# A change to a kernel

A Trainium2 kernel in raw Bass. Each change is traced through the code before it is run; then its result is given, and at the end why.

## The inputs

From the reference program:

~~~python
kernel_name = 'mk_gnn_preln_d2_gnn_r16_5cc7c0'
~~~

The reference program's inputs, by name, type and shape:

~~~text
x: float32 [3125, 768]
src: int32 [50000]
dst: int32 [50000]
L0_gnn_W1: float32 [768, 768]
L0_gnn_b1: float32 [768]
L0_gnn_W2: float32 [768, 768]
L0_gnn_b2: float32 [768]
L1_gnn_W_fc: float32 [64, 64]
L1_gnn_attn_l: float32 [12, 64]
L1_gnn_attn_r: float32 [12, 64]
L1_gnn_W_res: float32 [64, 64]
~~~

## The kernel

This version passes the check below. Parts that the changes do not touch are left out, as marked.

~~~python
from contextlib import ExitStack
import concourse.bass as bass
from concourse import mybir
F32 = mybir.dt.float32
BF16 = mybir.dt.bfloat16
I32 = mybir.dt.int32
ALU = mybir.AluOpType
ACT = mybir.ActivationFunctionType
ds = bass.ds
P = 128
N = 3125
D = 768
E = 50000
H = 12
DH = D // H
NT = -(-N // P)
LAST = N - (NT - 1) * P
KB = D // P
HALVES = [(0, 512), (512, D - 512)]
EPS = 1e-5
SLOPE = 0.2
BIG = 3.0e38
PH = P // 2
HSTEP = 14
# ... lines 25 to 27 left out
XG = 5
# ... lines 29 to 32 left out
CPU = 4
UC = CPU + 1
# ... lines 35 to 40 left out
QB = 6
# ... lines 42 to 44 left out
UR = QB * US * UC
GB = D // US
# ... lines 47 to 49 left out
FRONT = 2 * P
TAIL = 1024
UH = US * H
WIN = UC * P
FH = DH + 1
FROW = H * FH + H
HG = H // US
FAR = float(1 << 60)
assert N <= 1 << SHIFT and OUT > N and UR <= P and QCAP % (2 * QB) == 0 and QCAP > QMAX and QCAP * US <= 512
assert HCOLS % (2 * HSTEP) == 0 and NT % XG == 0 and E % PACK == 0 and E // PACK <= P
def gnn_kernel(nc, x, src, dst, w1t, b1, w2t, b2, wfc, wfct, attn_lt, attn_rt, wrest, out):
    ctx = ExitStack()
    def sb(stack, name, shape, dt=F32):
        return stack.enter_context(nc.sbuf_tensor(name, shape, dt))
    def pb(stack, name, cols=512, dt=F32):
        return stack.enter_context(nc.psum_tensor(name, [P, cols], dt))
    def sem(stack, name):
        return stack.enter_context(nc.semaphore(name))
    def chained(eng, s):
        n = [0]
        def link(ins):
            n[0] += 1
            ins.then_inc(s, 1)
            eng.wait_ge(s, n[0])
        return link
    with ctx:
        table1 = nc.dram_tensor("table1", (NT * P, D), F32).ap()
        table2 = nc.dram_tensor("table2", (NT * P, D), F32).ap()
        table3 = nc.dram_tensor("table3", (NT * P, FROW), F32).ap()
        turned_table = nc.dram_tensor("turned_table", (NT * P, D), F32).ap()
        packed = nc.dram_tensor("packed", (FRONT + E + TAIL,), F32).ap()
# ... lines 81 to 84 left out
        nodes = sb(ctx, "nodes", [P, NT, D])
        ident = sb(ctx, "ident", [P, P])
# ... lines 87 to 89 left out
        passed = sem(ctx, "passed")
# ... lines 91 to 93 left out
        dinv = sb(before_gat, "dinv", [P, NT])
        by_unit = ExitStack()
        units = sb(by_unit, "units", [P, QCAP, TABLE], I32)
        same = sb(by_unit, "same", [UR, QCAP // QB, P], BF16)
        NA = NT - XG
        NB = QCAP // QB
        with ExitStack() as st:
# ... lines 101 to 105 left out
            lo_iota = sb(st, "lo_iota", [P, PH, HSTEP], BF16)
            hi_iota = sb(st, "hi_iota", [P, 2 * NT, HSTEP], BF16)
            lo_hot = sb(st, "lo_hot", [P, 2, PH, HSTEP], BF16)
            hi_hot = sb(st, "hi_hot", [P, 2, 2 * NT, HSTEP], BF16)
            zeros_b = sb(st, "zeros_b", [P, P], BF16)
# ... lines 111 to 113 left out
            counts = sb(st, "counts", [P, NT])
            junk = sb(st, "junk", [P, 2, D], BF16)
            neg_mean = sb(st, "neg_mean", [P, NA])
            squares = sb(st, "squares", [P, NA])
            eps = sb(st, "eps", [P, 1])
            stats = sb(st, "stats", [P, XG, 2, 6])
            mv = sb(st, "mv", [P, XG, 2])
            std = sb(st, "std", [P, NT])
            sc = sb(st, "sc", [P, NT])
            bi = sb(st, "bi", [P, NT])
# ... lines 124 to 127 left out
            row_no = sb(st, "row_no", [UR, P])
            by_place = sb(st, "by_place", [8, QB, US, UC])
            place = sb(st, "place", [UR, 8])
            fixed_end = sb(st, "fixed_end", [UR, 1])
            of_batch = sb(st, "of_batch", [QCAP, NB, UR], BF16)
# ... lines 133 to 157 left out
            chosen = sb(st, "chosen", [UR, NB * 4, US])
            value = sb(st, "value", [UR, NB, 4])
            left = sb(st, "left", [P, QCAP, US])
            share_a = sb(st, "share_a", [P, QCAP, US])
            share_b = sb(st, "share_b", [P, QCAP, US])
            row_e = sb(st, "row_e", [UR, NB])
# ... lines 164 to 170 stand in the diff
            out_u = sb(st, "out_u", [P, 2 * QB, US, UC])
            past_x = sb(st, "past_x", [P, 2 * QB, US])
            src_x = sb(st, "src_x", [P, 2 * QB, US])
            src_h = sb(st, "src_h", [P, 2 * QB, 2])
            ab = sb(st, "ab", [UR, 2, NB])
            row_d = sb(st, "row_d", [UR, 2, P + 1], I32)
            not_same = sb(st, "not_same", [UR, 2, P])
            from_a = sb(st, "from_a", [UR, 2, P])
            to_b = sb(st, "to_b", [UR, 2, P])
            ps_h = pb(st, "ps_h")
            ps_c = pb(st, "ps_c")
            ps_r = pb(st, "ps_r")
# ... lines 183 to 189 stand in the diff
            s_pool = sem(st, "s_pool")
            s_dve = sem(st, "s_dve")
            s_lo = sem(st, "s_lo")
            s_hdone = sem(st, "s_hdone")
            s_counts = sem(st, "s_counts")
            s_stat = sem(st, "s_stat")
            s_sqrt = sem(st, "s_sqrt")
            s_var = sem(st, "s_var")
            s_scale = sem(st, "s_scale")
            s_row = sem(st, "s_row")
            s_st = sem(st, "s_st")
            u_zero = sem(st, "u_zero")
            u_const = sem(st, "u_const")
            u_loaded = sem(st, "u_loaded")
            u_packed = sem(st, "u_packed")
            u_stored = sem(st, "u_stored")
# ... lines 206 to 215 stand in the diff
            CONST = 10
            STAGES = 5
            with nc.Block() as block:
                @block.sync
                def _(eng):
# ... lines 221 to 225 left out
                    for g in range(NT // XG):
                        r0, r1 = g * XG * P, min((g + 1) * XG * P, N)
                        full = (r1 - r0) // P
                        eng.dma_start(nodes[:, g * XG:g * XG + full, :], x[r0:r0 + full * P, :].rearrange("(t p) d -> p t d", p=P)).then_inc(s_x[g], 16)
                        if r0 + full * P < r1:
                            eng.dma_start(nodes[0:r1 - r0 - full * P, g * XG + full, :], x[r0 + full * P:r1, :]).then_inc(s_x[g], 16)
                    eng.wait_ge(u_packed, 1)
                    eng.dma_start(packed[0:FRONT].rearrange("(a c) -> a c", a=1), pad[:, 0:FRONT]).then_inc(u_stored, 16)
                    eng.dma_start(packed[FRONT + E:FRONT + E + TAIL].rearrange("(a c) -> a c", a=1), pad[:, :]).then_inc(u_stored, 16)
                    eng.dma_start(packed[FRONT:FRONT + E].rearrange("(p c) -> p c", c=PACK), pack_f[:, :]).then_inc(u_stored, 16)
# ... lines 236 to 242 stand in the diff
                    by_row = same_table.rearrange("(b q) s e -> b (q s e)", q=QB).rearrange("b (r e) -> r b e", e=P)
                    with eng.Fori(0, pairs) as i:
# ... lines 245 to 252 stand in the diff
                    eng.memset(hist_dst[:, HFULL:HCOLS], -1).then_inc(s_fill, 1)
                    eng.memset(nodes[:, NT - 1, :], 0.0).then_inc(s_fill, 1)
                    eng.memset(zeros_b[:, :], 0.0).then_inc(s_fill, 1)
                    eng.memset(pad[:, :], 0.0).then_inc(s_fill, 1)
                    eng.iota(lo_iota[:, :, :], pattern=[[1, PH], [0, HSTEP]], base=0, channel_multiplier=0, allow_small_or_imprecise_dtypes=True).then_inc(s_pool, 1)
                    eng.iota(hi_iota[:, :, :], pattern=[[1, 2 * NT], [0, HSTEP]], base=0, channel_multiplier=0, allow_small_or_imprecise_dtypes=True).then_inc(s_pool, 1)
                    eng.memset(eps[:, :], EPS).then_inc(s_pool, 1)
                    eng.memset(ident[:, :], 0.0).then_inc(s_pool, 1)
                    eng.memset(tri[:, :], 1.0).then_inc(s_pool, 1)
                    eng.wait_ge(s_pool, POOL)
                    eng.affine_select(out=ident[:, :], in_=ident[:, :], compare_op=ALU.not_equal, fill=1.0, base=0,
# ... lines 264 to 290 left out
                    eng.iota(by_place[0:1, :, :, :], pattern=[[0, QB], [0, US], [P, UC]], base=FRONT - 1, channel_multiplier=0, allow_small_or_imprecise_dtypes=True).then_inc(u_zero, 1)
                    eng.wait_ge(u_zero, ZERO + 6)
                    eng.sem_inc(u_const, 2)
                    eng.wait_ge(u_stored, 48)
                    eng.wait_ge(u_step, 4)
# ... lines 296 to 308 stand in the diff
                    eng.wait_ge(s_hd, 32)
                    link(eng.tensor_single_scalar(lo_i[:, :], hist_dst[:, :], PH - 1, ALU.bitwise_and))
                    link(eng.tensor_single_scalar(hi_i[:, :], hist_dst[:, :], PH.bit_length() - 1, ALU.arith_shift_right))
                    link(eng.tensor_copy(lo[:, :], lo_i[:, :]))
                    link(eng.tensor_copy(hi[:, :], hi_i[:, :]))
                    eng.wait_ge(u_loaded, 32)
                    eng.scalar_tensor_tensor(out=pack_f[:, :], in0=pack_d[:, :], scalar=float(1 << SHIFT), in1=pack_s[:, :], op0=ALU.mult, op1=ALU.add).then_inc(u_packed, 1)
                    eng.wait_ge(s_pool, POOL)
                    with eng.Fori(0, HCOLS // HSTEP // 2) as i:
                        for par in range(2):
                            eng.wait_ge(s_hdone, i * 2 + par + 1)
# ... lines 320 to 332 stand in the diff
                    share0 = of_tile[:, 2 * US:3 * US]
                    share = of_tile[:, 3 * US:4 * US]
                    link(eng.tensor_copy(upto[:, :], ps_c[0:NT, 0:US + 1]))
                    link(eng.tensor_tensor(n_of, upto[:, 1:US + 1], upto[:, 0:US], ALU.subtract))
# ... lines 337 to 340 left out
                    link(eng.tensor_reduce(fits[:, 1:2], over_m[:, :], mybir.AxisListType.X, ALU.add))
                    link(eng.tensor_scalar(fits[:, 0:1], fits[:, 1:2], float(P), None, ALU.is_le))
                    eng.tensor_reduce(tq[:, 1:2], over[:, :], mybir.AxisListType.X, ALU.add)
                    link(eng.tensor_scalar(fits[:, 1:2], fits[:, 0:1], -1.0, 1.0, ALU.mult, ALU.add))
                    link(eng.tensor_scalar(tq[:, 1:2], tq[:, 1:2], -1.0, 0.0, ALU.add, ALU.max))
                    link(eng.tensor_scalar(tq[:, 1:2], tq[:, 1:2], fits[:, 1:2], 1.0, ALU.mult, ALU.add))
                    eng.sem_inc(u_step, 1)
                    link(eng.tensor_scalar(share, over_m[:, :], float(-PART), fits[:, 0:1], ALU.add, ALU.mult))
                    eng.memset(share0[:, 0:1], 0.0)
                    link(eng.tensor_scalar(share, share, float(PART), None, ALU.add))
                    for s in range(1, US):
                        link(eng.tensor_tensor(share0[:, s:s + 1], share0[:, s - 1:s], share[:, s - 1:s], ALU.add))
                    eng.wait_ge(u_pe, 3)
                    link(eng.tensor_copy(base[:, :], ps_c[0:NT, 8:10]))
                    link(eng.tensor_tensor(qend[:, :], base[:, 1:2], tq[:, 1:2], ALU.add))
                    eng.sem_inc(u_step, 1)
                    eng.tensor_scalar(of_tile[:, 0:US], upto[:, 0:US], base[:, 0:1], None, ALU.add)
                    eng.tensor_copy(of_tile[:, 4 * US:4 * US + 1], base[:, 1:2])
                    link(eng.tensor_scalar(past[:, :], quad_no[:, :], qend[:, 0:1], None, ALU.is_lt))
                    link(eng.scalar_tensor_tensor(out=owner[:, :], in0=quad_no[:, :], scalar=base[:, 1:2], in1=past[:, :], op0=ALU.is_ge, op1=ALU.mult))
# ... lines 361 to 364 left out
                    link(eng.tensor_scalar(pairs_i[:, 1:2], qptr[:, NT:NT + 1], float(2 * QB + 1), float(-(-(1 << 16) // (2 * QB))), ALU.add, ALU.mult))
# ... lines 366 to 369 left out
                    link(eng.tensor_copy(of_quad[:, :], ps_h[0:QCAP, 64:64 + 4 * US + 1]))
                    link(eng.tensor_scalar(behind[:, :], of_quad[:, 4 * US:4 * US + 1], -float(CAP), quad_first[:, 0:1], ALU.mult, ALU.add))
                    eng.tensor_scalar(rest[:, :], of_quad[:, US:2 * US], behind[:, 0:1], None, ALU.subtract)
                    link(eng.tensor_scalar(first_i[:, :], of_quad[:, 0:US], behind[:, 0:1], float(E + 1), ALU.add, ALU.min))
# ... lines 374 to 379 left out
                    link(eng.tensor_tensor(parts[:, 3, :], extra[:, :], of_quad[:, 2 * US:3 * US], ALU.add))
                    eng.sem_inc(u_step, 1)
                    of_place = ident[0:QCAP, 0:QCAP].unsqueeze(2).to_broadcast([QCAP, QCAP, US])
                    eng.tensor_tensor(wide[:, :, :], of_place, rest[:, :].unsqueeze(1).to_broadcast([QCAP, QCAP, US]), ALU.mult)
                    eng.wait_ge(u_pe, 6)
                    link(eng.tensor_tensor(chosen[:, :, :], ps_r[0:UR, 0:NB * 4 * US].rearrange("p (x s) -> p x s", s=US),
                                           place[:, 1:US + 1].unsqueeze(1).to_broadcast([UR, NB * 4, US]), ALU.mult))
                    link(eng.tensor_reduce(value[:, :, :].rearrange("p b v -> p (b v)"), chosen[:, :, :], mybir.AxisListType.X, ALU.add))
                    eng.scalar_tensor_tensor(out=row_e[:, :], in0=value[:, :, 0], scalar=256.0, in1=value[:, :, 1], op0=ALU.mult, op1=ALU.add)
                    link(eng.tensor_scalar(ab[:, 0, :], value[:, :, 2], place[:, US + 1:US + 2], None, ALU.mult))
                    link(eng.tensor_tensor(row_e[:, :], row_e[:, :], ab[:, 0, :], ALU.subtract))
                    link(eng.tensor_scalar(row_i[:, :], row_e[:, :], place[:, 0:1], float(FRONT + E), ALU.add, ALU.min))
                    eng.sem_inc(u_step, 1)
                    for v in range(2):
                        last = eng.tensor_tensor(wide_b[:, v, :, :], of_place, parts[:, 2 + v, :].unsqueeze(1).to_broadcast([QCAP, QCAP, US]), ALU.mult)
# ... lines 395 to 420 stand in the diff
                        q0 = i * (2 * QB)
# ... lines 422 to 430 stand in the diff
                        eng.tensor_tensor(past_x[:, :, :], place_x, share_b[:, ds(q0, 2 * QB), :], ALU.is_ge)
                        eng.tensor_tensor(out_u[:, :, :, CPU], place_x, share_a[:, ds(q0, 2 * QB), :], ALU.is_lt).then_inc(u_dec, 1)
                        eng.wait_ge(u_dec, n0 + 1)
                        eng.sem_inc(u_done, 1)
                        eng.tensor_single_scalar(units[:, ds(q0, 2 * QB), 0:QX].rearrange("p q (s c) -> p q s c", c=CPU), both_i[:, :, :, 0:CPU], (1 << SHIFT) - 1, ALU.bitwise_and)
                        eng.tensor_single_scalar(src_u[:, :, :], both_i[:, :, :, CPU], (1 << SHIFT) - 1, ALU.bitwise_and)
                        eng.tensor_scalar(dst_u[:, :, :, :], both_i[:, :, :, :], SHIFT, UD - 1, ALU.arith_shift_right, ALU.bitwise_and)
                        eng.tensor_tensor(out_u[:, :, :, CPU], out_u[:, :, :, CPU], past_x[:, :, :], ALU.add)
                        pieces = [UR, 2, P]
# ... lines 440 to 442 left out
                        eng.tensor_single_scalar(row_d[:, :, :], row_d[:, :, :], SHIFT, ALU.arith_shift_right).then_inc(u_dec, 1)
                        eng.wait_ge(u_dec, n0 + 2)
                        eng.scalar_tensor_tensor(out=src_x[:, :, :], in0=out_u[:, :, :, CPU], scalar=1.0, in1=src_u[:, :, :], op0=ALU.is_lt, op1=ALU.mult)
                        eng.scalar_tensor_tensor(out=units[:, ds(q0, 2 * QB), QC:TABLE].bitcast(BF16), in0=out_u[:, :, :, :].rearrange("p q s c -> p q (s c)"), scalar=-float(P),
                                                 in1=dst_u[:, :, :, :].rearrange("p q s c -> p q (s c)"), op0=ALU.mult, op1=ALU.add)
                        eng.tensor_tensor(from_a[:, :, :], from_a[:, :, :], to_b[:, :, :], ALU.mult)
                        eng.tensor_tensor(not_same[:, :, :], row_d[:, :, 1:P + 1], row_d[:, :, 0:P], ALU.not_equal).then_inc(u_dec, 1)
                        eng.wait_ge(u_dec, n0 + 3)
                        eng.tensor_tensor(src_h[:, :, :], src_x[:, :, 0:2], src_x[:, :, 2:4], ALU.add)
                        eng.scalar_tensor_tensor(out=same[:, ds(i * 2, 2), :], in0=from_a[:, :, :], scalar=-BIG, in1=not_same[:, :, :], op0=ALU.mult, op1=ALU.mult).then_inc(u_dec, 1)
                        eng.wait_ge(u_dec, n0 + 4)
# ... lines 454 to 471 stand in the diff
                    eng.wait_ge(s_counts, 1)
                    eng.matmul(ps_c[0:NT, 0:US + 1], counts[:, :], cum[:, :], start=True, stop=True).then_inc(u_pe, 1)
                    eng.wait_ge(u_step, 1)
                    eng.matmul(ps_c[0:NT, 8:10], tri[:, :], tq[:, :], start=True, stop=True).then_inc(u_pe, 1)
                    eng.wait_ge(u_step, 2)
                    eng.transpose(ps_c[0:1, 64:64 + NT], base[:, 1:2], ident[0:NT, 0:NT])
                    eng.transpose(ps_c[0:1, 96:96 + NT], qend[:, :], ident[0:NT, 0:NT]).then_inc(u_pe, 1)
                    eng.wait_ge(u_step, 3)
                    eng.matmul(ps_h[0:QCAP, 64:64 + 4 * US + 1], owner[:, :], of_tile[:, :], start=True, stop=True).then_inc(u_pe, 1)
                    eng.wait_ge(u_step, 5)
                    for b in range(NB):
                        last = eng.matmul(ps_r[0:UR, b * 4 * US:(b + 1) * 4 * US], of_batch[:, b, :], parts[:, :, :].rearrange("p v s -> p (v s)"), start=True, stop=True, skip_group_check=True)
# ... lines 484 to 486 left out
                    eng.wait_ge(u_step, 7)
                    eng.matmul(ps_a[:, 0:QCAP * US], ones_b[0:QCAP, :], wide_b[:, 0, :, :].rearrange("p q s -> p (q s)"), start=True, stop=True)
                    eng.matmul(ps_b[:, 0:QCAP * US], ones_b[0:QCAP, :], wide_b[:, 1, :, :].rearrange("p q s -> p (q s)"), start=True, stop=True).then_inc(u_pe, 1)
                    pairs = eng.value_load(pairs_i[0:1, 0:1], min_val=1, max_val=QCAP // (2 * QB))
# ... lines 491 to 502 stand in the diff
                        for k in range(2 * XG):
                            j = g * XG + k % XG
                            n = 2 * g * XG + k
                            if n > 1:
                                eng.wait_ge(s_stat, n - 1)
                            if k < XG:
                                eng.activation(junk[:, n % 2, :], nodes[:, j, :], ACT.Copy, scale=-1.0 / D, accum_out=neg_mean[:, j:j + 1]).then_inc(s_stat, 1)
                            else:
                                eng.activation(junk[:, n % 2, :], nodes[:, j, :], ACT.Square, bias=neg_mean[:, j:j + 1], accum_out=squares[:, j:j + 1]).then_inc(s_stat, 1)
# ... lines 512 to 520 stand in the diff
                                       scale=sc[:, ds(j, 1)]).then_inc(s_row, 1)
        def staged(eng, lag, step):
            pairs = (NT - 1 - lag) // 2
            for j in range(lag):
                step(j, j % 2)
            with eng.Fori(0, pairs) as i:
# ... lines 527 to 532 left out
        def quads_of(eng, j, body):
            first = eng.value_load(qptr[0:1, ds(j, 1)], min_val=0, max_val=QMAX - 1)
            end = eng.value_load(qptr[0:1, ds(j + 1, 1)], min_val=1, max_val=QMAX)
            with eng.Fori(first, end) as q:
# ... lines 537 to 539 left out
        ring = sb(by_conv, "ring_c", [P, QC, D])
        hots = [sb(by_conv, f"hots{k}", [P, n, UD]) for k, n in enumerate((2 * CPU, 2 * CPU, US))]
        slot = [sb(by_conv, f"slot_c{t}", [P, QH + t], I32) for t in range(2)]
        weights = [sb(by_conv, f"weights{k}", [P, KB, D]) for k in range(2)]
        biases = [sb(by_conv, f"biases{k}", [P, D]) for k in range(2)]
        zero2 = sb(by_conv, "zero2", [P, 2])
        s_w = [sem(by_conv, f"s_w{k}") for k in range(2)]
        def convolution(tag, table, layer, first):
            with ExitStack() as st:
                w, bias_b = weights[layer], biases[layer]
                natural = sb(st, f"natural{tag}", [P, D])
                sum_t = sb(st, f"sum_t{tag}", [P, KB, P])
                ps_sum = [pb(st, f"ps_sum{b}{tag}", 1024) for b in range(2)]
                ps_y = pb(st, f"ps_y{tag}", 1024)
                ps_x = pb(st, f"ps_x{tag}", 1024)
# ... lines 555 to 568 left out
                def node(j):
                    return nodes[:, ds(j, 1), :].rearrange("p a d -> p (a d)")
# ... lines 571 to 575 left out
                with nc.Block() as block:
                    @block.gpsimd
                    def _(eng):
                        def fetch(q, nu):
                            def ask(t, k, landed):
                                eng.indirect_dma_start(out=ring[:, t * QH + k, :], out_offset=None, in_=table,
                                                       in_offset=bass.IndirectOffsetOnAxis(ap=slot[t][:, k:k + 1], axis=0)).then_inc(landed, 16)
                            for t in range(2):
                                eng.wait_ge(slot_ready[t], q + 1)
                                eng.sem_inc(passed, 1)
                                for s in range(2 * t, min(2 * t + 2, nu)):
                                    eng.wait_ge(unit_done[s], q + 1)
                                    eng.sem_inc(passed, 1)
                                    for c in range(CPU):
                                        ask(t, (s - 2 * t) * CPU + c, rows_in[s])
                            eng.wait_ge(extra_done, q + 1)
                            eng.sem_inc(passed, 1)
                            ask(1, QH, extra_in)
                        last = eng.value_load(qptr[0:1, NT - 1:NT], min_val=1, max_val=QMAX)
                        total = eng.value_load(qptr[0:1, NT:NT + 1], min_val=1, max_val=QMAX)
                        if not first:
                            pairs = eng.value_load(qptr[0:1, NT + 1:NT + 2], min_val=1, max_val=QCAP // (2 * QB))
                            eng.wait_ge(u_tab, pairs * 32)
                            eng.sem_inc(passed, 1)
                        with eng.Fori(0, last) as q:
                            fetch(q, US)
                        with eng.Fori(last, total) as q:
                            fetch(q, LU)
                    @block.sync
                    def _(eng):
                        if first:
                            for k, (wt, bias) in enumerate(((w1t, b1), (w2t, b2))):
                                for g in range(US):
                                    eng.dma_start(weights[k][g * UD:(g + 1) * UD, :, :], wt[g * GB:(g + 1) * GB, :].rearrange("(b i) n -> i b n", i=UD)).then_inc(s_w[k], 16)
                                eng.dma_start(biases[k][:, :], bias.rearrange("(a n) -> a n", a=1).to_broadcast([P, D])).then_inc(s_w[k], 16)
                        eng.wait_ge(s_w[layer], 80)
                    @block.scalar
                    def _(eng):
                        def next_slot(t, q):
                            eng.activation(slot[t][:, :], units[:, ds(q, 1), t * QH:(t + 1) * QH + t].rearrange("p a c -> p (a c)"), ACT.Copy).then_inc(slot_ready[t], 1)
                        def copy_own(j):
                            eng.wait_ge(s_nat, j * 2 + 1)
                            eng.activation(ps_x[:, 0:D], node(j), ACT.Copy).then_inc(s_nat, 1)
                            if not first:
# ... lines 620 to 622 left out
                                if isinstance(j, int) and j == NT - 1:
                                    eng.dma_start(nodes[0:LAST, j, :], x[j * P:N, :]).then_inc(s_xl, 16)
                                else:
                                    whole = x[0:(NT - 1) * P, :].rearrange("(t p) d -> p t d", p=P)
                                    eng.dma_start(nodes[:, ds(j, 1), :], whole[:, ds(j, 1), :]).then_inc(s_xl, 16)
                        def step(j):
                            if has(j, 0):
# ... lines 630 to 640 left out
                                eng.activation(natural[:, :], ps_x[:, 0:D], ACT.Copy).then_inc(s_nat, 1)
                                if not isinstance(j, int) or j + 1 < NT:
                                    copy_own(j + 1)
                            if first and has(j, 2):
                                jj = j - 2
                                eng.wait_ge(s_b, jj + 2)
                                eng.activation(node(jj), node(jj), ACT.Relu, scale=dinv[:, ds(jj, 1)]).then_inc(s_o, 1)
                                eng.wait_ge(s_o, jj + 1)
                                eng.dma_start(by_tile(table2)[:, ds(jj, 1), :], nodes[:, ds(jj, 1), :]).then_inc(s_st, 16)
# ... lines 650 to 654 left out
                        with eng.Fori(2, NT - 2) as j:
# ... lines 656 to 661 left out
                    def _(eng):
# ... lines 663 to 665 left out
                        for c0, n in HALVES:
                            last = eng.matmul(ps_x[:, c0:c0 + n], ident[:, :], nodes[:, 0, c0:c0 + n], start=True, stop=True)
                        last.then_inc(s_nat, 1)
                        def add(par, s, hot, rows, start=False):
                            for g in range(US):
                                last = eng.matmul(block_of(par, s, g), hot, rows[:, g * GB:(g + 1) * GB], start=start, stop=True, skip_group_check=True)
                            return last
                        def step(j, par):
                            if has(j, 0):
# ... lines 675 to 678 left out
                                for b in range(2):
                                    eng.matmul(ps_sum[par][:, b * 512:b * 512 + 2], ident[:, :], zero2[:, :], start=True, stop=True, skip_group_check=True)
                                def visit(q):
                                    for s in range(units_of(j)):
                                        eng.wait_ge(hot_ready[s // 2], q + 1)
                                        eng.wait_ge(rows_in[s], q * (16 * CPU) + 16 * CPU)
                                        for c in range(CPU):
                                            last = add(par, s, hots[s // 2][:, (s % 2) * CPU + c, :], ring[:, s * CPU + c, :])
# ... lines 687 to 690 left out
                                    for c0, n in HALVES:
                                        last = eng.matmul(ps_x[:, c0:c0 + n], hots[2][:, :, :].rearrange("p s d -> p (s d)"), ring[:, QX, c0:c0 + n], start=False, stop=True, skip_group_check=True)
# ... lines 693 to 705 left out
                    def _(eng):
# ... lines 707 to 716 left out
                        def step(j, par):
                            if has(j, 0):
# ... lines 719 to 726 left out
                                for s in range(US):
                                    for g in range(US):
                                        block_ = block_of(par, s, g)
                                        last = eng.tensor_tensor(block_, block_, natural[s * UD:(s + 1) * UD, g * GB:(g + 1) * GB], ALU.add)
# ... lines 731 to 738 left out
                            if has(j, 1):
# ... lines 740 to 742 left out
                                if first:
                                    eng.scalar_tensor_tensor(out=node(jj), in0=ps_y[:, 0:D], scalar=dinv[:, ds(jj, 1)], in1=bias_b[:, :], op0=ALU.mult, op1=ALU.add).then_inc(s_b, 1)
                                else:
                                    eng.wait_ge(s_xl, jj * 16 + 16)
                                    eng.scalar_tensor_tensor(out=node(jj), in0=ps_y[:, 0:D], scalar=dinv[:, ds(jj, 1)], in1=node(jj), op0=ALU.mult, op1=ALU.add).then_inc(s_b, 1)
                                    eng.wait_ge(s_b, jj + 2)
                                    eng.tensor_tensor(node(jj), node(jj), bias_b[:, :], ALU.add).then_inc(s_o, 1)
                                    eng.wait_ge(s_o, jj + 1)
                                    for h in range(2):
                                        eng.bn_stats(stats2[:, ds(jj, 1), h, :].rearrange("p a s -> p (a s)"),
                                                     nodes[:, ds(jj, 1), h * D // 2:(h + 1) * D // 2].rearrange("p a d -> p (a d)"))
# ... lines 754 to 760 left out
        with ExitStack() as st:
            mv = sb(st, "mv2", [P, NT, 2])
            std = sb(st, "std2", [P, NT])
            bi = sb(st, "bi2", [P, NT])
# ... lines 765 to 768 left out
            h2 = sb(st, "h2", [P, 2, D])
            h2_t = sb(st, "h2_t", [P, 2, D])
            ft = sb(st, "ft", [P, 2, FROW])
            ps_t = pb(st, "ps_t2", 1024)
            ps_f = [pb(st, f"ps_f{k}", 1536) for k in range(2)]
            s_w = sem(st, "s_w2")
            s_z = sem(st, "s_z2")
            s_var = sem(st, "s_var2")
            s_sqrt = sem(st, "s_sqrt2")
# ... lines 778 to 794 left out
            with nc.Block() as block:
                @block.sync
                def _(eng):
# ... lines 798 to 812 left out
                    with eng.Fori(0, NT // 2) as i:
# ... lines 814 to 821 left out
                def _(eng):
# ... lines 823 to 828 left out
                    for j in range(NT):
                        last = eng.bn_aggr(mv[:, j, :], stats2[:, j, :, :])
                    link(last)
                    eng.tensor_scalar(std[:, :], mv[:, :, 1], EPS, None, ALU.add).then_inc(s_var, 1)
                    eng.wait_ge(s_fold, 1)
                    for half, which in ((0, 0), (1, 1)):
                        rows = slice(half * DH, half * DH + DH)
                        for side in range(2):
                            v = ps_f[0][rows, side * H:(side + 1) * H].rearrange("p (k t) -> p k t", t=2)
# ... lines 838 to 841 left out
                    eng.wait_ge(s_sqrt, 1)
# ... lines 843 to 845 left out
                    def transposed(j, par, stored):
# ... lines 847 to 849 left out
                        eng.tensor_copy(h2_t[:, par, :], ps_t[:, 0:D]).then_inc(s_tc, 1)
# ... lines 851 to 872 left out
                def _(eng):
                    eng.wait_ge(s_var, 1)
                    eng.activation(std[:, :], std[:, :], ACT.Sqrt).then_inc(s_sqrt, 1)
                    eng.wait_ge(s_ready, 1)
                    def norm(j, par):
                        eng.activation(h2[:, par, :], nodes[:, ds(j, 1), :].rearrange("p a d -> p (a d)"), ACT.Relu, bias=bi[:, ds(j, 1)], scale=std[:, ds(j, 1)]).then_inc(s_h2, 1)
# ... lines 879 to 927 left out
        with ExitStack() as st:
            RB = QC * FROW
# ... lines 930 to 1024 left out
            def rows_landed(eng, q, bounds, seen):
                last_q, total = bounds
                def of(nu):
# ... lines 1028 to 1032 left out
                    by_parity(eng, eng.snap(q % 2), wait)
# ... lines 1034 to 1057 left out
            with nc.Block() as block:
                @block.gpsimd
                def _(eng):
# ... lines 1061 to 1066 left out
                    def fetch(q, nu):
                        def gather(b):
                            def ask(at, s):
                                eng.indirect_dma_start(out=ring[:, b * RB + at * FROW:b * RB + (at + 1) * FROW], out_offset=None, in_=table3,
                                                       in_offset=bass.IndirectOffsetOnAxis(ap=slot[:, b, at:at + 1], axis=0)).then_inc(landed[b][s], 16)
                            eng.wait_ge(slot_in, q * 16 + 16)
                            for s in list(range(nu - 1)) + [US, nu - 1]:
                                eng.wait_ge(used[s], q + 1)
                                eng.sem_inc(passed, 1)
                                for at in (QX,) if s == US else range(s * CPU, (s + 1) * CPU):
                                    ask(at, s)
                        by_parity(eng, eng.snap(q % 2), gather)
# ... lines 1079 to 1084 left out
                def _(eng):
# ... lines 1086 to 1092 left out
                    def store(jj):
                        eng.wait_ge(o_fin, jj + 2)
                        eng.sem_inc(passed, 1)
                        if isinstance(jj, int) and jj == NT - 1:
                            eng.dma_start(out[jj * P:N, :], nodes[0:LAST, jj, :]).then_inc(out_st, 16)
                        else:
                            whole = out[0:(NT - 1) * P, :].rearrange("(t p) d -> p t d", p=P)
                            eng.dma_start(whole[:, ds(jj, 1), :], nodes[:, ds(jj, 1), :]).then_inc(out_st, 16)
# ... lines 1101 to 1109 left out
                    def step(j):
                        def follow(q, nth, left):
# ... lines 1112 to 1114 left out
                            eng.sem_inc(passed, 1)
                            eng.wait_ge(slot_in, q * 16 + 32)
                            eng.sem_inc(passed, 1)
                            load_slot(which, q + 2)
                            eng.wait_ge(top_made, q + 1)
                            eng.sem_inc(passed, 1)
                            eng.wait_ge(r_done, q + 2)
                            eng.sem_inc(passed, 1)
# ... lines 1123 to 1133 left out
                    eng.sem_inc(passed, 1)
                    eng.wait_ge(slot_in, total * 16 + 32)
                    eng.sem_inc(passed, 1)
                    eng.wait_ge(out_st, NT * 16)
                @block.scalar
                def _(eng):
# ... lines 1140 to 1160 left out
                    def lay(j):
                        eng.wait_ge(o_made, j + 1)
                        eng.sem_inc(passed, 1)
# ... lines 1164 to 1169 left out
                    def step(j):
                        mine = units_of(j) - 1
                        def follow(q, nth, left):
# ... lines 1173 to 1187 left out
                            rows = ring[:, ds(eng.snap(eng.snap(q % 2) * RB + mine * CPU * FROW), CPU * FROW)]
# ... lines 1189 to 1205 left out
                def _(eng):
# ... lines 1207 to 1211 left out
                    def natural(j):
                        eng.wait_ge(turned_in, j * 16 + 16)
                        eng.sem_inc(passed, 1)
                        eng.wait_ge(o_laid, j + 1)
                        eng.sem_inc(passed, 1)
# ... lines 1217 to 1220 left out
                    def rescale(q, j):
                        eng.wait_ge(r_done, q + 1)
                        eng.sem_inc(passed, 1)
# ... lines 1224 to 1229 left out
                        eng.sem_inc(passed, 1)
# ... lines 1231 to 1234 left out
                        eng.sem_inc(passed, 1)
# ... lines 1236 to 1240 left out
                    def scores(q):
# ... lines 1242 to 1246 left out
                        eng.sem_inc(passed, 1)
# ... lines 1248 to 1252 left out
                        eng.sem_inc(passed, 1)
# ... lines 1254 to 1256 left out
                    def step(j):
                        nu = units_of(j)
                        def visit(q, nth, left):
                            eng.wait_ge(s_diff, q + 1)
                            eng.sem_inc(passed, 1)
# ... lines 1262 to 1265 left out
                            with eng.If(nth < 1):
# ... lines 1267 to 1270 left out
                                if has_before(j):
                                    eng.wait_ge(o_made, j)
                                    eng.sem_inc(passed, 1)
# ... lines 1274 to 1300 left out
                            eng.sem_inc(passed, 1)
# ... lines 1302 to 1311 left out
                def _(eng):
# ... lines 1313 to 1326 left out
                    eng.tensor_copy(ident_b[:, :], ident[:, :]).then_inc(g_const, 1)
# ... lines 1328 to 1341 left out
                    def divide(j, q):
# ... lines 1343 to 1345 left out
                        eng.reciprocal(rden[:, :, :], rden[:, :, :]).then_inc(o_den, 1)
# ... lines 1347 to 1349 left out
                        eng.tensor_tensor(o[:, :, :].rearrange("p s (r c) -> p s r c", c=DH), by_subtile(DH), rden[:, :, :].unsqueeze(3).to_broadcast([P, US, PR, DH]), ALU.mult).then_inc(o_made, 1)
                    def finish(j):
# ... lines 1352 to 1354 left out
                        eng.scalar_tensor_tensor(out=mine, in0=halves, scalar=0.0, in1=mine, op0=ALU.max, op1=ALU.add).then_inc(o_fin, 1)
                    def carry(q):
                        eng.tensor_copy(run[:, :], top[:, WIN:1 + WIN]).then_inc(c_chain, 1)
                    def rescale(q, nu):
# ... lines 1359 to 1363 left out
                        eng.scalar_tensor_tensor(out=ex[:, 2:3], in0=ex[:, 1:2], scalar=-1.0, in1=ex[:, 3:4], op0=ALU.add, op1=ALU.mult).then_inc(r_chain, 1)
                        eng.wait_ge(r_chain, n0 + 2)
                        eng.wait_ge(r_hot, q + 1)
                        eng.tensor_scalar(lift[:, :], ps_l[0:UH, 0:UD], ex[:, 2:3], None, ALU.mult).then_inc(r_lift, 1)
                        eng.wait_ge(r_all, q + 1)
                        eng.tensor_scalar(lifts[:, :], ps_l[:, 64:64 + US * PR], 1.0, None, ALU.add).then_inc(r_chain, 1)
# ... lines 1370 to 1372 left out
                        eng.tensor_tensor(sums, sums, lifts[:, :].rearrange("p (s r) -> p s r", r=PR).unsqueeze(3).to_broadcast([P, US, PR, FH]), ALU.mult).then_inc(r_done, 1)
                    def step(j):
                        nu = units_of(j)
                        def visit(q, nth, left):
# ... lines 1377 to 1386 left out
                            eng.tensor_tensor_scan(top[:, :], same[:, :], with_carry, -BIG, ALU.add, ALU.max).then_inc(z_max, 1)
                            eng.wait_ge(z_max, q + 1)
                            back = slice(None, None, -1)
                            eng.tensor_tensor_scan(top[:, 0:WIN][:, back], same[:, 1:1 + WIN][:, back], top[:, 0:WIN][:, back], top[:, WIN:1 + WIN], ALU.add, ALU.max).then_inc(top_made, 1)
# ... lines 1391 to 1402 left out
                            rows = ring[:, ds(eng.snap(par * RB), RB)].rearrange("p (c f) -> p c f", f=FROW)[:, :, 0:H * FH].rearrange("p c (h x) -> p c h x", x=FH)
                            for s in range(nu - 1):
                                mine = rows[:, s * CPU:(s + 1) * CPU, :, :]
                                eng.tensor_tensor(mine, mine, given_w[:, 0:CPU, s * H:(s + 1) * H].unsqueeze(3).to_broadcast([P, CPU, H, FH]), ALU.mult).then_inc(scaled[s], 1)
                                if s == 0:
                                    eng.tensor_reduce(shared_w, given_w[:, CPU, :].rearrange("p (s h) -> p h s", h=H), mybir.AxisListType.X, ALU.add).then_inc(wx_made, 1)
# ... lines 1409 to 1412 left out
                            eng.tensor_tensor(shared, shared, shared_w.unsqueeze(2).to_broadcast([P, H, FH]), ALU.mult).then_inc(scaled[US], 1)
# ... lines 1414 to 1451 left out
~~~

## The check

Each version is built for the chip and then run in the instruction-level simulator with its race detector on. The run must end, and the outputs must be finite and agree with the reference within bounds. A version can fail by a data race, a semaphore race, a deadlock, NaN or inf, wrong values, a read of memory that it has not written, or a refusal by the build. The simulator fills memory that was never written with NaN and refuses most reads of bytes that still belong to an earlier tile.

## Change 1, to the kernel above

~~~diff
--- before.py
+++ after.py
@@ -164,7 +164,7 @@
             row_i = sb(st, "row_i", [UR, NB], I32)
             row_slot = sb(st, "row_slot", [UR, 2], I32)
             pairs_i = sb(st, "pairs_i", [1, 2], I32)
-            rows = sb(st, "rows", [UR, 2, P + 1])
+            rows = sb(st, "rows", [UR, 2, 2, P + 1])
             both_i = sb(st, "both_i", [P, 2 * QB, US, UC], I32)
             src_u = sb(st, "src_u", [P, 2 * QB, US], I32)
             dst_u = sb(st, "dst_u", [P, 2 * QB, US, UC], I32)
@@ -183,7 +183,7 @@
             ps_left = pb(st, "ps_left")
             ps_a = pb(st, "ps_a")
             ps_b = pb(st, "ps_b")
-            ps_cols = pb(st, "ps_cols")
+            ps_cols = pb(st, "ps_cols", 1024)
             s_fill = sem(st, "s_fill")
             s_hd = sem(st, "s_hd")
             s_x = [sem(st, f"s_x{g}") for g in range(NT // XG)]
@@ -206,10 +206,10 @@
             u_step = sem(st, "u_step")
             u_pe = sem(st, "u_pe")
             u_slot = sem(st, "u_slot")
+            u_done = sem(st, "u_done")
             u_dec = sem(st, "u_dec")
             u_rows = sem(st, "u_rows")
             u_cols = sem(st, "u_cols")
-            u_done = sem(st, "u_done")
             FILL = 4
             POOL = 5
             ZERO = 5
@@ -236,7 +236,7 @@
                     def store_rows(j):
                         eng.wait_ge(s_row, j + 1)
                         eng.dma_start(by_tile(table1)[:, ds(j, 1), :], nodes[:, ds(j, 1), :]).then_inc(s_st, 16)
-                    with eng.Fori(0, NA) as j:
+                    with eng.Fori(0, NT) as j:
                         store_rows(j)
                     eng.wait_ge(u_step, 4)
                     pairs = eng.value_load(pairs_i[0:1, 0:1], min_val=1, max_val=QCAP // (2 * QB))
@@ -245,8 +245,6 @@
                         eng.wait_ge(u_dec, i * STAGES + STAGES + 1)
                         eng.dma_start(unit_table[:, ds(i * (2 * QB), 2 * QB), :], units[:, ds(i * (2 * QB), 2 * QB), :]).then_inc(u_tab, 16)
                         eng.dma_start(by_row[:, ds(i * 2, 2), :], same[:, ds(i * 2, 2), :]).then_inc(u_tab, 16)
-                    for j in range(NA, NT):
-                        store_rows(j)
                     eng.wait_ge(s_st, NT * 16)
                 @block.gpsimd
                 def _(eng):
@@ -296,13 +294,20 @@
                     pairs = eng.value_load(pairs_i[0:1, 0:1], min_val=1, max_val=QCAP // (2 * QB))
                     eng.wait_ge(u_step, 6)
                     with eng.Fori(0, pairs) as i:
+                        eng.wait_ge(u_cols, i + 1)
+                        eng.sem_inc(passed, 1)
                         eng.wait_ge(u_done, i + 1)
                         eng.tensor_copy(row_slot[:, :], row_i[:, ds(i * 2, 2)]).then_inc(u_slot, 1)
                         eng.wait_ge(u_slot, i + 1)
                         eng.sem_inc(passed, 1)
-                        for k in range(2):
-                            eng.indirect_dma_start(out=rows[:, k, :], out_offset=None, in_=packed.rearrange("(a c) -> a c", a=1),
-                                                   in_offset=bass.IndirectOffsetOnAxis(ap=row_slot[:, k:k + 1], axis=1)).then_inc(u_rows, 16)
+                        def fetch(b):
+                            for k in range(2):
+                                eng.indirect_dma_start(out=rows[:, b, k, :], out_offset=None, in_=packed.rearrange("(a c) -> a c", a=1),
+                                                       in_offset=bass.IndirectOffsetOnAxis(ap=row_slot[:, k:k + 1], axis=1)).then_inc(u_rows, 16)
+                        with eng.If(eng.snap(i % 2) < 1):
+                            fetch(0)
+                        with eng.Else():
+                            fetch(1)
                 @block.vector
                 def _(eng):
                     link = chained(eng, s_dve)
@@ -320,13 +325,32 @@
                             for hot_, numbers, n, given in ((lo_hot, lo_iota, PH, lo), (hi_hot, hi_iota, 2 * NT, hi)):
                                 eng.tensor_tensor(hot_[:, par, :, :], numbers[:, :, :],
                                                   given[:, ds((i * 2 + par) * HSTEP, HSTEP)].unsqueeze(1).to_broadcast([P, n, HSTEP]), ALU.is_equal).then_inc(s_lo, 1)
+                    eng.wait_ge(s_x[NT // XG - 1], 32)
+                    for j in range(XG):
+                        for h in range(2):
+                            last = eng.bn_stats(stats[:, j, h, :], nodes[:, NA + j, h * D // 2:(h + 1) * D // 2])
+                    link(last)
+                    for j in range(XG):
+                        last = eng.bn_aggr(mv[:, j, :], stats[:, j, :, :])
+                    link(last)
+                    eng.tensor_scalar(std[:, NA:NT], mv[:, :, 1], EPS, None, ALU.add).then_inc(s_var, 1)
                     eng.wait_ge(u_pe, 1)
                     link(eng.tensor_copy(place[:, :], ps_c[0:UR, 128:136]))
                     link(eng.tensor_scalar(fixed_end[:, :], place[:, US + 1:US + 2], -float(P), float(P), ALU.mult, ALU.add))
                     eng.wait_ge(s_hdone, 3 + HCOLS // HSTEP)
-                    link(eng.tensor_copy(counts[:, :], ps_h[:, 0:NT]))
+                    for u in range(2):
+                        last = eng.tensor_copy(counts[u * PH:(u + 1) * PH, :], ps_h[0:PH, 0:2 * NT].rearrange("p (t u) -> p t u", u=2)[:, :, u])
+                    link(last)
+                    eng.sem_inc(s_counts, 1)
                     eng.tensor_scalar(dinv[:, :], counts[:, :], 1.0, None, ALU.add).then_inc(s_var, 1)
-                    eng.sem_inc(s_counts, 1)
+                    eng.wait_ge(s_sqrt, 2)
+                    link(eng.reciprocal(std[:, :], std[:, :]))
+                    eng.wait_ge(s_sqrt, 3)
+                    link(eng.reciprocal(dinv[:, :], dinv[:, :]))
+                    link(eng.tensor_tensor(sc[:, :], std[:, :], dinv[:, :], ALU.mult))
+                    eng.tensor_tensor(bi[:, 0:NA], neg_mean[:, :], sc[:, 0:NA], ALU.mult)
+                    link(eng.scalar_tensor_tensor(out=bi[:, NA:NT], in0=mv[:, :, 0], scalar=-1.0, in1=sc[:, NA:NT], op0=ALU.mult, op1=ALU.mult))
+                    eng.sem_inc(s_scale, 1)
                     eng.wait_ge(u_const, CONST)
                     eng.wait_ge(u_pe, 2)
                     n_of = of_tile[:, US:2 * US]
@@ -395,26 +419,10 @@
                     link(last)
                     eng.sem_inc(u_step, 1)
                     eng.tensor_scalar(ab[:, 1, :], value[:, :, 3], place[:, US + 1:US + 2], fixed_end[:, 0:1], ALU.mult, ALU.add)
-                    eng.wait_ge(s_x[NT // XG - 1], 32)
-                    for j in range(XG):
-                        for h in range(2):
-                            last = eng.bn_stats(stats[:, j, h, :], nodes[:, NA + j, h * D // 2:(h + 1) * D // 2])
-                    link(last)
-                    for j in range(XG):
-                        last = eng.bn_aggr(mv[:, j, :], stats[:, j, :, :])
-                    link(last)
-                    eng.tensor_scalar(std[:, NA:NT], mv[:, :, 1], EPS, None, ALU.add).then_inc(s_var, 1)
                     eng.wait_ge(u_pe, 7)
                     for t, ps in ((left, ps_left), (share_a, ps_a), (share_b, ps_b)):
                         last = eng.tensor_copy(t[:, :, :].rearrange("p q s -> p (q s)"), ps[:, 0:QCAP * US])
                     link(last)
-                    eng.wait_ge(s_sqrt, 3)
-                    eng.reciprocal(dinv[:, :], dinv[:, :])
-                    link(eng.reciprocal(std[:, :], std[:, :]))
-                    link(eng.tensor_tensor(sc[:, :], std[:, :], dinv[:, :], ALU.mult))
-                    eng.tensor_tensor(bi[:, 0:NA], neg_mean[:, :], sc[:, 0:NA], ALU.mult)
-                    link(eng.scalar_tensor_tensor(out=bi[:, NA:NT], in0=mv[:, :, 0], scalar=-1.0, in1=sc[:, NA:NT], op0=ALU.mult, op1=ALU.mult))
-                    eng.sem_inc(s_scale, 1)
                     pairs = eng.value_load(pairs_i[0:1, 0:1], min_val=1, max_val=QCAP // (2 * QB))
                     eng.sem_inc(u_dec, 1)
                     with eng.Fori(0, pairs) as i:
@@ -422,9 +430,9 @@
                         n0 = i * STAGES + 1
                         quads = [P, 2 * QB, US]
                         eng.wait_ge(u_dec, n0)
-                        eng.wait_ge(u_cols, i + 1)
-                        eng.tensor_copy(both_i[:, :, :, :].rearrange("p q s c -> p (q s c)"), ps_cols[:, 0:2 * UR])
-                        eng.tensor_copy(row_d[:, :, :], rows[:, :, :])
+                        eng.wait_ge(u_cols, i + 2)
+                        eng.tensor_copy(both_i[:, :, :, :].rearrange("p q s c -> p (q s c)"), ps_cols[:, :].rearrange("p (b c) -> p b c", b=2)[:, ds(eng.snap(i % 2), 1), 0:2 * UR].rearrange("p b c -> p (b c)"))
+                        eng.tensor_copy(row_d[:, :, :], rows[:, ds(eng.snap(i % 2), 1), :, :].rearrange("p a k c -> p (a k) c"))
                         eng.tensor_tensor(out_u[:, :, :, 0:CPU], posn[:, :, 0:CPU].unsqueeze(1).to_broadcast([P, 2 * QB, US, CPU]),
                                           left[:, ds(q0, 2 * QB), :].unsqueeze(3).to_broadcast([P, 2 * QB, US, CPU]), ALU.is_ge)
                         place_x = posn[:, :, CPU].unsqueeze(1).to_broadcast(quads)
@@ -454,18 +462,17 @@
                         eng.tensor_tensor(units[:, ds(q0, 2 * QB), QX:QC], src_h[:, :, 0:1], src_h[:, :, 1:2], ALU.add).then_inc(u_dec, 1)
                 @block.tensor
                 def _(eng):
+                    eng.sem_inc(u_cols, 1)
                     eng.wait_ge(s_fill, FILL)
                     eng.sem_inc(s_hdone, 1)
-                    eng.matmul(ps_h[:, 0:NT], zeros_b[:, :], zeros_b[:, 0:NT], start=True, stop=True).then_inc(s_hdone, 1)
+                    eng.matmul(ps_h[:, 0:2 * NT], zeros_b[:, :], zeros_b[:, 0:2 * NT], start=True, stop=True).then_inc(s_hdone, 1)
                     with eng.Fori(0, HCOLS // HSTEP // 2) as i:
                         for par in range(2):
                             eng.wait_ge(s_lo, (i * 2 + par) * 2 + 2)
                             for k in range(HSTEP):
-                                for u in range(2):
-                                    last = eng.matmul(ps_h[u * PH:(u + 1) * PH, 0:NT], lo_hot[:, par, :, k], hi_hot[:, par, :, k].rearrange("p (t u) -> p t u", u=2)[:, :, u],
-                                                      start=False, stop=True, skip_group_check=True)
+                                last = eng.matmul(ps_h[0:PH, 0:2 * NT], lo_hot[:, par, :, k], hi_hot[:, par, :, k], start=False, stop=True, skip_group_check=True)
                             last.then_inc(s_hdone, 1)
-                    eng.matmul(ps_h[:, 0:NT], zeros_b[:, :], zeros_b[:, 0:NT], start=False, stop=True,
+                    eng.matmul(ps_h[:, 0:2 * NT], zeros_b[:, :], zeros_b[:, 0:2 * NT], start=False, stop=True,
                                skip_group_check=True).then_inc(s_hdone, 1)
                     eng.wait_ge(u_const, CONST)
                     eng.matmul(ps_c[0:UR, 128:136], by_place[:, :, :, :].rearrange("p q s c -> p (q s c)"), ident[0:8, 0:8], start=True, stop=True).then_inc(u_pe, 1)
@@ -491,12 +498,17 @@
                     with eng.Fori(0, pairs) as i:
                         eng.wait_ge(u_rows, i * 32 + 32)
                         eng.sem_inc(passed, 1)
-                        for k in range(2):
-                            last = eng.transpose(ps_cols[:, k * UR:(k + 1) * UR], rows[:, k, 1:P + 1], ident[0:UR, 0:UR])
-                        last.then_inc(u_cols, 1)
+                        def turn(b):
+                            for k in range(2):
+                                last = eng.transpose(ps_cols[:, b * 512 + k * UR:b * 512 + (k + 1) * UR], rows[:, b, k, 1:P + 1], ident[0:UR, 0:UR])
+                            last.then_inc(u_cols, 1)
+                        with eng.If(eng.snap(i % 2) < 1):
+                            turn(0)
+                        with eng.Else():
+                            turn(1)
                 @block.scalar
                 def _(eng):
-                    eng.sem_inc(u_done, 1)
+                    eng.sem_inc(u_done, 2)
                     eng.wait_ge(s_pool, POOL)
                     for g in range(NA // XG):
                         eng.wait_ge(s_x[g], 16)
@@ -512,9 +524,9 @@
                     eng.wait_ge(s_stat, 2 * NA)
                     eng.activation(std[:, 0:NA], squares[:, :], ACT.Sqrt, bias=eps[:, 0:1], scale=1.0 / D).then_inc(s_sqrt, 1)
                     eng.wait_ge(s_var, 1)
+                    eng.activation(std[:, NA:NT], std[:, NA:NT], ACT.Sqrt).then_inc(s_sqrt, 1)
+                    eng.wait_ge(s_var, 2)
                     eng.activation(dinv[:, :], dinv[:, :], ACT.Sqrt).then_inc(s_sqrt, 1)
-                    eng.wait_ge(s_var, 2)
-                    eng.activation(std[:, NA:NT], std[:, NA:NT], ACT.Sqrt).then_inc(s_sqrt, 1)
                     eng.wait_ge(s_scale, 1)
                     with eng.Fori(0, NT) as j:
                         eng.activation(nodes[:, ds(j, 1), :], nodes[:, ds(j, 1), :], ACT.Relu, bias=bi[:, ds(j, 1)],
~~~

### Trace

1. Hunks in order.
- `rows` becomes `[UR, 2, 2, P + 1]`.
- `ps_cols` becomes 1024 columns, two banks.
- `u_done` is declared earlier.
- Sync stores all NT tiles before the unit loop; the trailing store loop goes.
- Gpsimd gains a wait on `u_cols` and fetches into `rows[:, b]`.
- Vector moves the tile 20..24 statistics and the scale work ahead of the unit planning, and `counts` comes from two copies.
- The old vector places are removed.
- The vector loop waits `u_cols` at `i + 2` and reads half `i % 2`.
- Tensor increments `u_cols` first, makes the histogram `[64, 50]`, and transposes into bank `b`.
- Scalar gives `u_done` 2 and swaps its last two square roots.

2. Space. `rows` grows by 2 * 129 * 4 = 1032 bytes a partition; the SBUF total cannot be formed from the printed lines. PSUM: `ps_h`, `ps_c`, `ps_r`, `ps_left`, `ps_a`, `ps_b` are six banks and `ps_cols` two, so eight of eight. Could an outer scope hold a ninth? `convolution` takes two `ps_sum` of 1024, `ps_y` and `ps_x` of 1024, also eight banks, so the outer scopes hold none. Unprinted lines in this `st` could only be guessed at; the seven `pb` lines stand together.

3. Shapes. `wide_b`, `HG` and the fetch of four units give US = 4, so UR = 6 * 4 * 5 = 120. Transposes land at `b * 512 + 0..239`, inside bank `b`. `ps_cols[...]` as `p b c` with c = 512, sliced to one `b` and 0:240, merges to 240 columns, matching `both_i` at 12 * 4 * 5 = 240. `rows[:, ds(...), :, :]` has strides 258 and 129, so `(a k)` merges to 2 by 129, matching `row_d`. The Vector read from PSUM has one PSUM input. The chip rules hold.

4. Handshake, trip 0. Tensor's `eng.sem_inc(u_cols, 1)` gives 1 and scalar's `eng.sem_inc(u_done, 2)` gives 2. Gpsimd passes `u_cols >= 1` and `u_done >= 1`, writes `row_slot`, and fetches into `rows[:, 0]`; `u_rows` reaches 32. Tensor passes 32, writes bank 0, `u_cols` = 2. Vector waits `i + 2` = 2: met only by that transpose.

5. Trip 1. Gpsimd waits `u_cols >= 2`, so trip 0's transposes are complete, hence both trip 0 gathers. May it overwrite `row_slot` while a gather still reads the offsets? No: the full 32 on `u_rows` stands before those transposes. `u_done >= 2` is already met by scalar. Gathers go into `rows[:, 1]`, and the transposes into bank 1 while Vector may read bank 0. The banks differ, so the Trainium skill's PSUM rule, which forbids two engines in one bank and quadrant at once, is not touched.

6. Trip 2 and a middle trip. Gpsimd needs `u_done >= 3` = 2 + Vector's trip 0. That increment follows `eng.wait_ge(u_dec, n0 + 1)`, met by the `out_u` compare that stands behind both copies of `ps_cols` and `rows` on Vector's FIFO. So gather 2 cannot overwrite `rows[:, 0]` early. Does tensor wait for Vector's read of bank 0? Not directly, but its `u_rows >= 96` comes from gathers issued after that `u_done`. At trip i the same chain needs Vector trip i - 2 and tensor trip i - 1. Neither wait points forward, so there is no cycle. On the last trip, Vector's wait of `pairs + 1` equals 1 plus `pairs` transposes.

7. Can different increments meet one wait? Two gathers share `u_rows`, but trip i + 1's gathers come only after `u_cols >= i + 2`, behind tensor's wait on trip i. Hence never more than one pair is in flight, and 32(i + 1) means both have landed. On `u_done`, Vector's first increment is behind gpsimd's trip 0, which already saw scalar's. `u_cols` is incremented by tensor alone. No ambiguity.

8. Branches. `with eng.If(eng.snap(i % 2) < 1)` resembles `eng.If(nth < 1)` printed elsewhere, and `eng.snap(q % 2)` is printed too. `eng.Else()` has no printed use; `by_parity`, where one would be expected, is left out. This stays an open builder question, not evidence of a refusal.

9. Histogram. The output is now `[64, 50]`: column = `dst >> 6` = 2t + u, row = `dst & 63`. Node 200 has hi 3, lo 8: t = 1, u = 1, and should be `counts[72, 1]`. The copy for u = 1 reads `ps_h[8, 3]` into `counts[64 + 8, 1]`. Right. The pads of -1 give hi = -1, matching none of 0..49. The starting matmul covers `ps_h[:, 0:50]` with `start=True`, so the bits are set and zeros stored before accumulation. The increments still total 3 + HCOLS // HSTEP, as awaited.

10. Input partitions 0..63 go to output partitions 64..127. Is that legal? The Trainium skill's Vector page models input and output start quadrants separately for one instruction, and its prohibition concerns two SBUF inputs in different quadrants; this copy has one PSUM input. It does call the lanes independent, but the operand's start partition comes from its own access pattern. The two copies write disjoint halves, and `link(last)` follows before `counts` is read.

11. Later use of `ps_h`: the `owner` matmul with `start=True` at column 64 waits `u_step` 3, raised by Vector after the counts copies and their link. No read is exposed.

12. Statistics order. Vector: `std[:, NA:NT]` raises `s_var` to 1, `dinv` raises it to 2. Scalar: `s_sqrt` 1 for `0:NA`, then `s_var >= 1` and the root of `NA:NT` gives 2, then `s_var >= 2` and the root of `dinv` gives 3. Vector inverts `std` at 2 and `dinv` at 3. The swaps agree on both sides. `neg_mean` comes before the scalar's `s_stat` wait, hence before `s_sqrt` 3.

13. Does the early block deadlock? Vector waits on the `s_x` DMAs, `u_pe` 1, `s_hdone`, then scalar's roots. Scalar needs only `s_x`, `s_stat` and `s_var`. Tensor reaches `u_pe` 1 without waiting on `s_counts`. No back edge appears. The left-out lines hold `CONST`'s earlier increments, unchanged by the diff.

14. Sync. With `s_scale` early, `s_row` rises to 25 without needing unit work, so `Fori(0, NT)` ends and then `u_step >= 4` is met. Vector never waits on `u_tab`, so late unit stores do not block Vector; `units` and `same` use separate slices per pair. The 25 stores meet `eng.wait_ge(s_st, NT * 16)`. Gpsimd's `u_stored` DMAs are issued before these stores.

15. The removed block stood between `ab[:, 1, :]` and the `u_pe` 7 wait. `ab[:, 1, :]` is still followed by `link(last)` after the three copies, ahead of the loop that reads it. `nodes` is still protected: scalar's in-place pass waits `s_scale`, behind Vector's `s_x` wait and its `bn_stats` reads.

16. Weighing. No certain fault emerged. The riskiest access is tensor's write of bank `i % 2` against Vector's read two trips back, closed through `eng.wait_ge(u_done, i + 1)` with the starting 2, and the gathers' `u_rows`. The remaining doubts are the unseen SBUF total and the `eng.Else()` form. The forecast is a pass.

Verdict before the run: it passes the check (chance of passing: 87 in 100).

### Result

The version passed the check. It also gave the right result on a Trainium2 chip.

## Why change 1 passed

A near version failed with a data race:

~~~text
PsumBankConflict: PSUM bank conflict (core 0): PE WRITE(ps_cols) and the earlier DVE READ(ps_cols) both use PSUM bank 6, partitions 0-31, and nothing orders them: the earlier instruction is DVE instruction #141 and engine PE is only synchronized with DVE instructions through #136.
Prior Instruction I-444 : DVE TensorCopy wait:S[u_cols]>=R[DVE_tmp_441] out=[dt.int32@both_i_set:[[240, 128], [1, 240]]] in=[dt.float32@ps_cols_set:[[512, 128], [1, 240]]] 
[cut]
~~~

From that version to this one:

~~~diff
--- before.py
+++ after.py
@@ -184,5 +184,5 @@
             ps_a = pb(st, "ps_a")
             ps_b = pb(st, "ps_b")
-            ps_cols = pb(st, "ps_cols")
+            ps_cols = pb(st, "ps_cols", 1024)
             s_fill = sem(st, "s_fill")
             s_hd = sem(st, "s_hd")
@@ -432,5 +432,5 @@
                         eng.wait_ge(u_dec, n0)
                         eng.wait_ge(u_cols, i + 2)
-                        eng.tensor_copy(both_i[:, :, :, :].rearrange("p q s c -> p (q s c)"), ps_cols[:, 0:2 * UR])
+                        eng.tensor_copy(both_i[:, :, :, :].rearrange("p q s c -> p (q s c)"), ps_cols[:, :].rearrange("p (b c) -> p b c", b=2)[:, ds(eng.snap(i % 2), 1), 0:2 * UR].rearrange("p b c -> p (b c)"))
                         eng.tensor_copy(row_d[:, :, :], rows[:, ds(eng.snap(i % 2), 1), :, :].rearrange("p a k c -> p (a k) c"))
                         eng.tensor_tensor(out_u[:, :, :, 0:CPU], posn[:, :, 0:CPU].unsqueeze(1).to_broadcast([P, 2 * QB, US, CPU]),
@@ -501,5 +501,5 @@
                         def turn(b):
                             for k in range(2):
-                                last = eng.transpose(ps_cols[:, k * UR:(k + 1) * UR], rows[:, b, k, 1:P + 1], ident[0:UR, 0:UR])
+                                last = eng.transpose(ps_cols[:, b * 512 + k * UR:b * 512 + (k + 1) * UR], rows[:, b, k, 1:P + 1], ident[0:UR, 0:UR])
                             last.then_inc(u_cols, 1)
                         with eng.If(eng.snap(i % 2) < 1):
~~~

The likeliest break was Tensor overwriting a unit pair's columns while Vector still copied them out. Scalar's `eng.sem_inc(u_done, 2)` lets Pool fetch trip 1 before Vector's trip 0 is done, so trip 1's transposes may run during Vector's read of trip 0. What keeps this right is `ps_cols[:, b * 512 + k * UR:...]`: 512 fp32 columns are one 2 KiB bank, so trips 0 and 1 use different banks, and Vector selects the same half with `eng.snap(i % 2)`. On trip 2 bank 0 returns, but Pool needs `u_done` of 3, which Vector raises after its trip 0 copies, and Tensor waits for the resulting gathers at `u_rows` 96.

The near version kept the doubled `rows` but left one bank in `ps_cols`. Its message names a PE write and DVE instruction #141, a `TensorCopy` from `ps_cols` to `both_i`, both in bank 6, with PE synchronized only through #136. That is the same pair with the bank split removed. In the kernel before the change the starting value of `u_done` was 1, so even trip 1's gathers waited for Vector's trip 0.

The rule is the Trainium skill's PSUM page's: two engines must not access one bank and quadrant at once.

The trace in hindsight. The forecast was right. Steps 5 and 6 decided it: different banks for adjacent trips, and `u_done` with `u_rows` ordering the reuse two trips later.

Step 14 is false in "Gpsimd's `u_stored` DMAs": the three `packed` DMAs that give 48 are issued on `block.sync`; Pool only waits for them. They do precede the stores, so its conclusion stands.

Step 3 took US = 4 from lines that do not print it; the near message's 240 columns give UR = 120 and so US = 4. Step 13 rests partly on left-out increments of `u_const`, and its "only" is false: scalar also waits at `eng.wait_ge(s_pool, POOL)`, which Pool's two `iota` and three `memset` increments meet, so its conclusion stands. Step 15 speaks of one removed block; a second, from `eng.wait_ge(s_sqrt, 3)` to `eng.sem_inc(s_scale, 1)`, stood after the three copies and their `link(last)`. The pass settles the open doubts: the SBUF total, `eng.Else()`, and the `counts` copy from partitions 0..63 to 64..127, which also gave the right result on the chip.

To carry over. When a handshake's starting credit is raised so that a producer may run one trip ahead, check that every buffer on the path is doubled or guarded by another wait, as the single `row_slot` is by `eng.wait_ge(u_cols, i + 1)`, and that a PSUM buffer that is doubled instead of guarded has its halves in different banks or quadrants.
